# A change to a kernel

A Trainium2 kernel in Tile for eight cores. Each change is traced through the code before it is run; then its result is given, and at the end why.

## The inputs

From the reference program:

~~~python
kernel_name = 'mk_recurrent_d1_jaxref_r8_4da4af'
~~~

The reference program's inputs, by name, type and shape, before any split over the cores:

~~~text
L0_attn_x: bfloat16 [8, 512, 128]
L0_attn_Wkqv: bfloat16 [4, 128, 384]
L0_attn_Wm1: bfloat16 [4, 128, 256]
L0_attn_bm1: bfloat16 [4, 256]
L0_attn_Wm2: bfloat16 [4, 128, 128]
L0_attn_bm2: bfloat16 [4, 128]
L0_attn_gn_g: bfloat16 [4, 128]
L0_attn_gn_b: bfloat16 [4, 128]
L0_attn_Wf1: bfloat16 [4, 128, 256]
L0_attn_bf1: bfloat16 [4, 256]
L0_attn_Wf2: bfloat16 [4, 256, 128]
L0_attn_bf2: bfloat16 [4, 128]
L0_attn_ln_g: bfloat16 [4, 128]
L0_attn_ln_b: bfloat16 [4, 128]
L0_ffn_gate_w: bfloat16 [128, 8]
L0_ffn_w1: bfloat16 [8, 128, 512]
L0_ffn_b1: bfloat16 [8, 512]
L0_ffn_w2: bfloat16 [8, 512, 128]
L0_ffn_b2: bfloat16 [8, 128]
~~~

## The kernel

This version passes the check below.

~~~python
import numpy as np
import ml_dtypes
import concourse.bass as bass
import concourse.tile as tile
from concourse import mybir
from contextlib import ExitStack
BF = mybir.dt.bfloat16
FH = mybir.dt.float16
F32 = mybir.dt.float32
AF = mybir.ActivationFunctionType
OP = mybir.AluOpType
AX = mybir.AxisListType
L, S, D, NT, E = 4, 512, 128, 4, 8
ZS = 1.0 / 256.0
PS = 1.0 / 256.0
def input_shard_spec():
    return {"L0_attn_x": (("core_a", "core_b", "hbm"), None, None)}
def kernel(tc: tile.TileContext, ins: dict, outs: list) -> None:
    nc = tc.nc
    out = outs[0]
    V, A, P, T = nc.vector, nc.scalar, nc.gpsimd, nc.tensor
    eye = np.eye(128, dtype=np.float32)
    one = np.ones((128, 128), np.float32)
    tok = np.arange(512, dtype=np.float32).reshape(4, 128).T
    rn_np = (1.0 + np.sqrt(tok)) * np.sqrt(128.0) * ZS
    desc_np = np.tile(np.arange(8, 0, -1, dtype=np.float32)[None, :], (128, 4))
    cf_np = np.concatenate([rn_np, np.full((128, 4), -0.5), np.full((128, 4), 1e-5), desc_np], 1).astype(np.float32)
    blob = np.concatenate(
        [
            eye.astype(ml_dtypes.bfloat16).view(np.uint16),
            eye.astype(np.float16).view(np.uint16),
            (np.triu(one) * ZS).astype(np.float16).view(np.uint16),
            np.ascontiguousarray(cf_np).view(np.uint16),
        ],
        1,
    )
    c_d = nc.inline_tensor(np.ascontiguousarray(blob).view(np.float32), name="c_d")
    EPSM = float(1e-5 * PS * PS)
    with ExitStack() as es:
        cp = es.enter_context(tc.sbuf_pool(name="const", bufs=1))
        wk = es.enter_context(tc.sbuf_pool(name="work", bufs=2))
        sm = es.enter_context(tc.sbuf_pool(name="small", bufs=4))
        dr = es.enter_context(tc.tile_pool(name="dr", bufs=1, space=bass.MemoryType.DRAM))
        ps = es.enter_context(tc.psum_pool(name="ps", bufs=4))
        pz = es.enter_context(tc.psum_pool(name="pz", bufs=1))
        pm = es.enter_context(tc.psum_pool(name="pm", bufs=3))
        def pst(shape, dt=F32, name="c"):
            return ps.tile(shape, dt, tag="c", name=name)
        def pmt(shape, dt=F32, name="m"):
            return pm.tile(shape, dt, tag="m", name=name)
        misc = pz.tile([128, 256], F32, name="misc")
        X = cp.tile([128, 4, 128], BF, name="X")
        x_d = ins["L0_attn_x"][0]
        nc.sync.dma_start(out=X[:], in_=x_d.rearrange("(t p) d -> p t d", p=128))
        cst = cp.tile([128, blob.shape[1] // 2], F32, name="cst")
        nc.sync.dma_start(out=cst[:], in_=c_d[:])
        wkqv = [cp.tile([128, n, 384], BF, name=f"wkqv{n}") for n in (1, L - 1)]
        wm1 = [cp.tile([128, n, 256], BF, name=f"wm1{n}") for n in (1, L - 1)]
        wkqv_d = ins["L0_attn_Wkqv"].rearrange("l d f -> d l f")
        wm1_d = ins["L0_attn_Wm1"].rearrange("l d f -> d l f")
        nc.sync.dma_start(out=wkqv[0][:], in_=wkqv_d[:, 0:1, :])
        nc.sync.dma_start(out=wm1[0][:], in_=wm1_d[:, 0:1, :])
        R = cp.tile([128, 128], BF, name="R")
        rows, NR = {}, 40
        names = ["L0_attn_gn_g", "L0_attn_gn_b", "L0_attn_bf2", "L0_attn_ln_g", "L0_attn_ln_b", "L0_attn_bm2"]
        def param_rows(nms, eng):
            for nm in nms:
                r = 8 + 4 * names.index(nm)
                eng.dma_start(out=R[r : r + 4, :], in_=ins[nm][:, :])
                rows[nm] = r
        param_rows(names[3:], nc.sync)
        nc.sync.dma_start(out=R[32:40, :], in_=ins["L0_attn_bf1"].rearrange("l (h d) -> (l h) d", d=128))
        gw = cp.tile([128, 8], BF, name="gw")
        nc.sync.dma_start(out=gw[:], in_=ins["L0_ffn_gate_w"][:, :])
        XP = cp.tile([128, 4, 128], BF, name="XP")
        nc.sync.dma_start(out=XP[:], in_=x_d.rearrange("(p k) d -> p k d", k=4))
        wm2 = cp.tile([128, L, 128], BF, name="wm2")
        nc.sync.dma_start(out=wm2[:], in_=ins["L0_attn_Wm2"].rearrange("l d f -> d l f"))
        wf1 = cp.tile([128, L, 256], BF, name="wf1")
        nc.sync.dma_start(out=wf1[:], in_=ins["L0_attn_Wf1"].rearrange("l d f -> d l f"))
        wf2 = cp.tile([128, L, 2, 128], BF, name="wf2")
        nc.sync.dma_start(out=wf2[:], in_=ins["L0_attn_Wf2"].rearrange("l (h p) d -> p l h d", p=128))
        lgB = cp.tile([128, L, 128], BF, name="lgB")
        nc.sync.dma_start(out=lgB[:], in_=ins["L0_attn_ln_g"][:, :].partition_broadcast(128))
        lbB = cp.tile([128, L, 128], BF, name="lbB")
        nc.sync.dma_start(out=lbB[:], in_=ins["L0_attn_ln_b"][:, :].partition_broadcast(128))
        nc.sync.dma_start(out=wkqv[1][:], in_=wkqv_d[:, 1:L, :])
        nc.sync.dma_start(out=wm1[1][:], in_=wm1_d[:, 1:L, :])
        w1 = cp.tile([128, E, 128, 4], BF, name="w1")
        nc.sync.dma_start(out=w1[:].rearrange("p e f c -> p e (f c)"), in_=ins["L0_ffn_w1"].rearrange("e d f -> d e f"))
        w2 = cp.tile([128, E, 4, 128], BF, name="w2")
        nc.sync.dma_start(out=w2[:].rearrange("p e c d -> p e (c d)"), in_=ins["L0_ffn_w2"].rearrange("e (p c) d -> p e (c d)", p=128))
        b1r = cp.tile([8, 128, 4], BF, name="b1r")
        b2r = cp.tile([8, 128], BF, name="b2r")
        nc.sync.dma_start(out=b1r[:].rearrange("e f c -> e (f c)"), in_=ins["L0_ffn_b1"][:, :])
        nc.sync.dma_start(out=b2r[:], in_=ins["L0_ffn_b2"][:, :])
        identb = cst[:, 0:64].bitcast(BF)
        ident, upper = cst[:, 64:128].bitcast(FH), cst[:, 128:192].bitcast(FH)
        cf = cst[:, 192:236]
        rn, nhalf, epst = cf[:, 0:4], cf[:, 4:8], cf[:, 8:12]
        desc = cf[:, 12:44].rearrange("p (t e) -> p t e", e=8)
        onesb = cp.tile([128, 128], BF, name="onesb")
        invN = cp.tile([128, 128], BF, name="invN")
        inv128 = cp.tile([128, 128], BF, name="inv128")
        cent = cp.tile([128, 128], FH, name="cent")
        ones1_t = cp.tile([1, 256], FH, name="ones1")
        epsc_t = cp.tile([1, 1], FH, name="epsc")
        ones1, epsc = ones1_t[:], epsc_t[:]
        first = len(nc.cur_bb.bb.instructions)
        es.enter_context(nc.allow_low_precision(reason="rounded for the ones matmul either way"))
        wide = cp.tile([128, 256], BF, name="wide")
        V.memset(wide[:], 0.0)
        V.memset(epsc, float(np.sqrt(128 * 1e-5)))
        warm = cp.tile([1, 1], FH, name="warm")
        A.activation(out=warm[:], in_=epsc, func=AF.Gelu)
        V.memset(ones1, 1.0)
        V.memset(onesb[:], 1.0)
        V.memset(invN[:], 1.0 / 65536.0)
        V.memset(inv128[:], 1.0 / 128.0)
        P.dma_start(out=R[0:8, :], in_=ins["L0_attn_bm1"].rearrange("l (h d) -> (l h) d", d=128))
        param_rows(names[:3], P)
        def rsqrt(dst, src, n):
            P.tensor_tensor(out=dst, in0=src, in1=nhalf[:, 0:n], op=OP.pow)
        NB = [2]
        jobs, clock, banks = [], [0], [0, 0]
        class Job:
            def __init__(self, stages, deps=(), rel=None):
                self.stages, self.deps, self.rel = stages, list(deps), rel
                self.at, self.last, self.eng = 0, -1, None
                jobs.append(self)
            def step(self, budget):
                eng, cost, fn = self.stages[self.at][:3]
                need = self.stages[self.at][3:]
                if budget is None:
                    for d in need:
                        while d.at < len(d.stages):
                            d.step(None)
                else:
                    if any(d.at < len(d.stages) or d.last == clock[0] for d in need):
                        return False
                    if budget.get(eng, 0) < 0.5 * cost:
                        return False
                    if self.at and self.eng != eng and self.last == clock[0]:
                        return False
                    if not self.at:
                        if any(d.at < len(d.stages) or d.last == clock[0] for d in self.deps):
                            return False
                        if self.rel is not None and banks[0] >= NB[0]:
                            return False
                    budget[eng] -= cost
                if not self.at and self.rel is not None:
                    banks[0] += 1
                fn()
                if self.at == self.rel:
                    if budget is None:
                        banks[0] -= 1
                    else:
                        banks[1] += 1
                self.last, self.eng = clock[0], eng
                self.at += 1
                return True
        def fill(keep=True, **budget):
            clock[0] += 1
            banks[:] = [banks[0] - banks[1], 0]
            for jb in list(jobs):
                while jb.at < len(jb.stages) and jb.step(budget):
                    pass
                if jb.at == len(jb.stages):
                    jobs.remove(jb)
            if keep:
                pulse(int(budget.get("T", 0) / 0.107))
        def force(jb):
            while jb.at < len(jb.stages):
                while not jb.at and jb.rel is not None and banks[0] - banks[1] >= NB[0]:
                    o = next(o for o in jobs if o.rel is not None and 0 < o.at <= o.rel)
                    o.step(None)
                jb.step(None)
        def flush():
            while jobs:
                fill(T=9, V=9, A=9, P=9, keep=False)
        def pulse(n):
            for _ in range(n):
                T.matmul(misc[:, 0:256], lhsT=wide[:, 0:128], rhs=wide[:], start=True, stop=True)
        PT = cp.tile([128, 40], F32, name="PT")
        bmA = cp.tile([128, L], F32, name="bmA")
        bmG = cp.tile([128, L], F32, name="bmG")
        bmS = cp.tile([128, L], F32, name="bmS")
        ngn = cp.tile([128, L], F32, name="ngn")
        gbm = cp.tile([128, L], F32, name="gbm")
        def params():
            pt_ps = pmt([128, 64], BF, "pt_ps")
            T.transpose(pt_ps[:, 0:NR], R[0:NR, :], identb[0:NR, 0:NR])
            V.tensor_copy(out=PT[:, 0:NR], in_=pt_ps[:, 0:NR])
        def params2():
            V.tensor_scalar(out=bmG[:], in0=PT[:, 1:8:2], scalar1=0.5, scalar2=None, op0=OP.mult)
            V.tensor_scalar(out=bmA[:], in0=PT[:, 0:8:2], scalar1=PS, scalar2=None, op0=OP.mult)
        def params3():
            g = PT[:, rows["L0_attn_gn_g"] : rows["L0_attn_gn_g"] + 4]
            V.tensor_scalar(out=bmS[:], in0=PT[:, rows["L0_attn_bm2"] : rows["L0_attn_bm2"] + 4], scalar1=PS, scalar2=None, op0=OP.mult)
            V.tensor_scalar(out=ngn[:], in0=g, scalar1=-1.0, scalar2=None, op0=OP.mult)
            V.tensor_tensor(out=gbm[:], in0=g, in1=bmS[:], op=OP.mult)
        def par(nm, i):
            return PT[:, rows[nm] + i : rows[nm] + i + 1]
        AT, W1f, W2h, Wbar, Wf2c = ([None] * L for _ in range(5))
        tmp = {}
        def prep_a(l):
            def t(i):
                def f():
                    if i == 0:
                        tmp["tpw", l] = pmt([128, 3, 128], BF, "tpw")
                    T.transpose(tmp["tpw", l][:, i, :], wkqv[l > 0][:, max(l - 1, 0), i * 128 : (i + 1) * 128], identb)
                return f
            def ev():
                tmp["wT", l] = wk.tile([128, 3, 128], BF, name="wT")
                A.activation(out=tmp["wT", l][:], in_=tmp["tpw", l][:], func=AF.Copy)
            def f1():
                tmp["fold", l] = pmt([128, 384], F32, "fold")
                wT = tmp["wT", l]
                T.matmul(tmp["fold", l][:, 0:128], lhsT=wT[:, 1, :], rhs=wT[:, 0, :], start=True, stop=True)
            def f2():
                T.matmul(tmp["fold", l][:, 128:384], lhsT=tmp["wT", l][:, 2, :], rhs=wm1[l > 0][:, max(l - 1, 0), :], start=True, stop=True)
            def ev2():
                fw = cp.tile([128, 384], FH, name=f"fw{l}")
                A.activation(out=fw[:], in_=tmp["fold", l][:], func=AF.Copy)
                AT[l], W1f[l] = fw[:, 0:128], fw[:, 128:384]
            return [("T", 0.1, t(0)), ("T", 0.1, t(1)), ("T", 0.1, t(2)), ("A", 0.37, ev), ("T", 0.1, f1), ("T", 0.2, f2), ("A", 0.37, ev2)]
        def prep_b1(l):
            def h2_():
                h2 = W2h[l] = cp.tile([128, 128], BF, name=f"w2h{l}")
                ws = tmp["ws", l] = cp.tile([128, 1], F32, name=f"ws{l}")
                A.activation(out=h2[:], in_=wm2[:, l, :], func=AF.Copy, scale=0.5, accum_out=ws[:])
            def wb_():
                wb = Wbar[l] = cp.tile([128, 128], BF, name=f"wb{l}")
                A.activation(out=wb[:], in_=invN[:], func=AF.Copy, scale=tmp["ws", l][:])
            return [("A", 0.25, h2_), ("A", 0.25, wb_)]
        b2c = cp.tile([128, L, 2], BF, name="b2c")
        gbb = cp.tile([128, L], F32, name="gbb")
        bfr = cp.tile([128, L, 2], F32, name="bfr")
        def params4():
            r2, rg, rm = (rows["L0_attn_" + n] for n in ("bf2", "gn_b", "bm2"))
            V.tensor_copy(out=b2c[:, :, 0], in_=PT[:, r2 : r2 + 4])
            V.tensor_tensor(out=gbb[:], in0=PT[:, rg : rg + 4], in1=PT[:, r2 : r2 + 4], op=OP.add)
            V.tensor_scalar(out=b2c[:, :, 1], in0=PT[:, rm : rm + 4], scalar1=PS, scalar2=None, op0=OP.mult)
        def params5():
            bp = pmt([128, 8], F32, "bp")
            for l in range(L):
                for h in range(2):
                    T.matmul(bp[:, 2 * l + h : 2 * l + h + 1], lhsT=wf1[:, l, h * 128 : h * 128 + 128], rhs=b2c[:, l, 0:1], start=True, stop=True)
            V.tensor_tensor(out=bfr[:].rearrange("p l h -> p (l h)"), in0=PT[:, 32:40], in1=bp[:], op=OP.subtract)
        def prep_b2(l):
            def rs_(h):
                def f():
                    if h == 0:
                        tmp["rs", l] = cp.tile([128, 2], F32, name=f"rs{l}")
                    junk = wk.tile([128, 128], BF, name="junk")
                    A.activation(out=junk[:], in_=wf2[:, l, h, :], func=AF.Copy, scale=-1.0 / 128, accum_out=tmp["rs", l][:, h : h + 1])
                return f
            def wc_(h):
                def f():
                    if h == 0:
                        Wf2c[l] = cp.tile([128, 2, 128], FH, name=f"wf2c{l}")
                    A.activation(out=Wf2c[l][:, h, :], in_=wf2[:, l, h, :], func=AF.Identity, bias=tmp["rs", l][:, h : h + 1])
                return f
            return [("A", 0.25, rs_(0)), ("A", 0.25, rs_(1)), ("A", 0.25, wc_(0)), ("A", 0.25, wc_(1))]
        def now(stages):
            for _, _, f in stages:
                f()
        def stats(x, name, ts):
            m = cp.tile([128, len(ts), 2], F32, name=f"mv{name}")
            sts = [sm.tile([128, 6], F32, name="st0") for _ in ts]
            for k, t in enumerate(ts):
                V.bn_stats(out=sts[k][:], in_=x[:, t, :])
            for k, t in enumerate(ts):
                V.bn_aggr(out=m[:, k, :], in_=sts[k][:])
            v = sm.tile([128, 4], F32, name="ve0")[:, 0 : len(ts)]
            V.tensor_tensor(out=v, in0=m[:, :, 1], in1=epst[:, 0 : len(ts)], op=OP.add)
            r = cp.tile([128, len(ts)], F32, name=f"rstd{name}")
            rsqrt(r[:], v, len(ts))
            return m, r
        def new_h(eng):
            h = wk.tile([128, 4, 132], FH, name="htok")
            eng.memset(h[:, :, 128:129], 1.0)
            return h
        pulse(14)
        pa0 = prep_a(0)
        now(pa0[:4])
        pulse(3)
        now(pa0[4:])
        htok = new_h(V)
        xnT = cp.tile([128, 512], FH, name="xnT")
        mr = [stats(X, f"a{hf}", (2 * hf, 2 * hf + 1)) for hf in range(2)]
        V.tensor_scalar(out=cent[:], in0=ident, scalar1=-1.0 / 128.0, scalar2=None, op0=OP.add)
        for hf in range(2):
            mv0, rstd0 = mr[hf]
            tp = pst([128, 2, 128], FH, "tp")
            for k in range(2):
                t = 2 * hf + k
                V.tensor_scalar(out=htok[:, t, 0:128], in0=X[:, t, :], scalar1=mv0[:, k, 0:1], scalar2=rstd0[:, k : k + 1], op0=OP.subtract, op1=OP.mult)
                T.transpose(tp[:, k, :], htok[:, t, 0:128], ident)
            A.activation(out=xnT[:, hf * 256 : hf * 256 + 256], in_=tp[:].rearrange("p t d -> p (t d)"), func=AF.Copy)
        mvp, rstdp = stats(XP, "p", (0, 1, 2, 3))
        xT = cp.tile([128, 512], BF, name="xT")
        xnP = cp.tile([128, 512], FH, name="xnP")
        lg = cp.tile([128, 4, 8], F32, name="lg")
        dd = cp.tile([128, 4, 8], F32, name="dd")
        m8 = cp.tile([128, 4, 8], F32, name="m8")
        sel = cp.tile([128, 4, 8], F32, name="sel")
        selb = cp.tile([128, 8, 4], BF, name="selb")
        sT32 = cp.tile([32, 128], BF, name="sT32")
        sd = dr.tile([8, 512], BF, name="sd")
        selB = cp.tile([128, 8, 512], BF, name="selB")
        sel8 = cp.tile([8, 512], BF, name="sel8")
        te = cp.tile([128, 4, 8], F32, name="te")
        dn = cp.tile([128, 4, 8], F32, name="dn")
        cw = cp.tile([128, 4], F32, name="cw")
        hcw = cp.tile([128, 4], F32, name="hcw")
        xm = cp.tile([128, 8, 512], FH, name="xm")
        hm = cp.tile([128, 4, 512], FH, name="hm")
        yacc = cp.tile([128, 4, 128], F32, name="yacc")
        ff = cp.tile([128, 4, 128], F32, name="ff")
        gg = cp.tile([128, 4, 128], F32, name="gg")
        xo = cp.tile([128, 4, 128], F32, name="xo")
        G1 = cp.tile([128, 2, 128], F32, name="G1")
        X1 = cp.tile([128, 2, 128], F32, name="X1")
        HL = cp.tile([128, 4, 128], F32, name="HL")
        HB = cp.tile([128, 4, 128], F32, name="HB")
        B4 = [128, 4, 8]
        def route_t():
            xp = tmp["xp"] = pmt([128, 4, 128], BF, "xp")
            for t in range(4):
                T.transpose(xp[:, t, :], XP[:, t, :], identb)
        def route_x():
            A.activation(out=xT[:], in_=tmp["xp"][:].rearrange("p t d -> p (t d)"), func=AF.Copy)
        def route_l():
            lp = tmp["lp"] = pmt([128, 5, 8], F32, "lp")
            for t in range(4):
                T.matmul(lp[:, t, :], lhsT=xT[:, t * 128 : (t + 1) * 128], rhs=gw[:], start=True, stop=True)
            T.matmul(lp[:, 4, :], lhsT=onesb[:], rhs=gw[:], start=True, stop=True)
        def route_g():
            lp = tmp["lp"]
            gsum = sm.tile([128, 8], F32, name="gsum")
            V.tensor_copy(out=gsum[:], in_=lp[:, 4, :])
            nm = sm.tile([128, 4], F32, name="nm")
            V.tensor_scalar(out=nm[:], in0=mvp[:, :, 0], scalar1=-1.0, scalar2=None, op0=OP.mult)
            for t in range(4):
                V.scalar_tensor_tensor(out=lg[:, t, :], in0=gsum[:], scalar=nm[:, t : t + 1], in1=lp[:, t, :], op0=OP.mult, op1=OP.add)
        def route_m():
            lm = sm.tile([128, 4], F32, name="lm")
            V.tensor_reduce(out=lm[:], in_=lg[:], axis=AX.X, op=OP.max)
            V.tensor_tensor(out=dd[:], in0=lg[:], in1=lm[:].unsqueeze(2).to_broadcast(B4), op=OP.subtract)
            V.scalar_tensor_tensor(out=m8[:], in0=dd[:], scalar=0.0, in1=desc, op0=OP.is_ge, op1=OP.mult)
            fm = sm.tile([128, 4], F32, name="fm")
            V.tensor_reduce(out=fm[:], in_=m8[:], axis=AX.X, op=OP.max)
            V.tensor_tensor(out=selb[:].rearrange("p e t -> p t e"), in0=m8[:], in1=fm[:].unsqueeze(2).to_broadcast(B4), op=OP.is_equal)
            V.tensor_tensor(out=sel[:], in0=m8[:], in1=fm[:].unsqueeze(2).to_broadcast(B4), op=OP.is_equal)
        def route_s():
            tmp["sp_"] = pmt([32, 128], BF, "sp_")
            T.transpose(tmp["sp_"][:], selb[:].rearrange("p e t -> p (e t)"), identb)
        def route_d():
            V.tensor_copy(out=sT32[:], in_=tmp["sp_"][:])
            nc.sync.dma_start(out=sd[:, :].rearrange("e (t p) -> (e t) p", p=128), in_=sT32[:])
            nc.sync.dma_start(out=selB[:], in_=sd[:, :].partition_broadcast(128))
            nc.sync.dma_start(out=sel8[:], in_=sd[:, :])
            V.tensor_tensor(out=dd[:], in0=dd[:], in1=rstdp[:].unsqueeze(2).to_broadcast(B4), op=OP.mult)
        def route_e():
            A.activation(out=te[:], in_=dd[:], func=AF.Tanh, scale=0.5)
        def route_w():
            V.tensor_scalar(out=dn[:], in0=te[:], scalar1=-1.0, scalar2=1.0, op0=OP.mult, op1=OP.add)
            V.reciprocal(out=dn[:], in_=dn[:])
            V.scalar_tensor_tensor(out=dn[:], in0=te[:], scalar=1.0, in1=dn[:], op0=OP.add, op1=OP.mult)
            V.tensor_reduce(out=cw[:], in_=dn[:], axis=AX.X, op=OP.add)
            V.reciprocal(out=cw[:], in_=cw[:])
            V.tensor_scalar(out=hcw[:], in0=cw[:], scalar1=0.5, scalar2=None, op0=OP.mult)
        def route_p():
            P.tensor_copy(out=xnP[:].rearrange("d (k p) -> d k p", k=4), in_=xnT[:].rearrange("d (p k) -> d k p", k=4))
        def moe_xm(e):
            eng, key, cost = (V, "V", 0.34) if e < 5 else (P, "P", 1.1)
            return [(key, cost, lambda: eng.tensor_tensor(out=xm[:, e, :], in0=xnP[:], in1=selB[:, e, :], op=OP.mult))]
        EO = [5, 0, 6, 1, 2, 7, 3, 4]
        def moe_w1(c, jx):
            k = ("hp", c)
            def mm(e):
                def f():
                    if e == EO[0]:
                        tmp[k] = pmt([128, 512], F32, "hp")
                    if e < 0:
                        T.matmul(tmp[k][:], lhsT=b1r[:, :, c], rhs=sel8[:], start=False, stop=True)
                    else:
                        T.matmul(tmp[k][:], lhsT=w1[:, e, :, c], rhs=xm[:, e, :], start=(e == EO[0]), stop=False)
                return f
            ev = lambda: A.activation(out=hm[:, c, :], in_=tmp[k][:], func=AF.Gelu)
            return [("T", 0.23, mm(e), jx[e]) for e in EO] + [("T", 0.23, mm(-1))] + [("A", 0.48, ev)]
        def moe_w2(e):
            key = ("yp", e)
            def mm(t, c):
                def f():
                    if (t, c) == (0, 0):
                        tmp[key] = pmt([128, 4, 128], F32, "yp")
                    T.matmul(tmp[key][:, t, :], lhsT=hm[:, c, t * 128 : (t + 1) * 128], rhs=w2[:, e, c, :], start=(c == 0), stop=(c == 3))
                return f
            def ev():
                if e == 0:
                    V.tensor_copy(out=yacc[:], in_=tmp[key][:])
                else:
                    V.copy_predicated(yacc[:], sel[:, :, e].unsqueeze(2).to_broadcast([128, 4, 128]).bitcast(mybir.dt.uint32), tmp[key][:])
            return [("T", 0.06, mm(t, c)) for t in range(4) for c in range(4)] + [("V", 0.6, ev)]
        def moe_b2(hf):
            key = ("e", hf)
            def b():
                tmp[key] = pmt([128, 2, 128], F32, "bp2")
                for k in range(2):
                    t = 2 * hf + k
                    T.matmul(tmp[key][:, k, :], lhsT=sel8[:, t * 128 : (t + 1) * 128], rhs=b2r[:], start=True, stop=True)
            def c():
                V.tensor_copy(out=ff[:, 2 * hf : 2 * hf + 2, :], in_=tmp[key][:])
            return [("T", 0.13, b), ("V", 0.34, c)]
        def moe_h(dst, row):
            def f():
                P.tensor_tensor(out=dst[:], in0=row[:, L - 1, :].unsqueeze(1).to_broadcast([128, 4, 128]), in1=hcw[:].unsqueeze(2).to_broadcast([128, 4, 128]), op=OP.mult)
            return [("P", 1.2, f)]
        def moe_end(hf):
            ts = slice(2 * hf, 2 * hf + 2)
            def f():
                V.tensor_tensor(out=ff[:, ts, :], in0=yacc[:, ts, :], in1=ff[:, ts, :], op=OP.add)
            def th(k):
                def g():
                    t = 2 * hf + k
                    if k == 0:
                        tmp["tg", hf] = cp.tile([128, 2, 128], F32, name=f"tg{hf}")
                    A.activation(out=tmp["tg", hf][:, k, :], in_=ff[:, t, :], func=AF.Tanh, scale=hcw[:, t : t + 1])
                return g
            def g2():
                V.scalar_tensor_tensor(out=gg[:, ts, :], in0=tmp["tg", hf][:], scalar=1.0, in1=ff[:, ts, :], op0=OP.add, op1=OP.mult)
            return [("V", 0.34, f), ("A", 0.3, th(0)), ("A", 0.3, th(1)), ("V", 0.34, g2)]
        def queue_jobs():
            Job([("V", 0.8, route_w)])
            for l in range(1, L):
                preps[l] = [Job(prep_a(l), rel=6)]
            for l in (1, 2):
                preps[l] += [Job(prep_b1(l)), Job(prep_b2(l))]
        def queue_moe():
            NB[0] = 3
            jx = [Job(moe_xm(e)) for e in range(E)]
            j1 = [Job(moe_w1(c, jx), rel=9) for c in range(4)]
            preps[3] += [Job(prep_b1(3)), Job(prep_b2(3))]
            jb = [Job(moe_h(HL, lgB)), Job(moe_h(HB, lbB))] + [Job(moe_b2(hf), deps=j1[:2], rel=1) for hf in range(2)]
            j2 = [Job(moe_w2(e), deps=j1, rel=16) for e in range(E)]
            for hf in range(2):
                ends.append(Job(moe_end(hf), deps=j2 + jb))
        fin, preps, ends = {}, {}, []
        def evac(eng, dst, src):
            if eng is A:
                A.activation(out=dst, in_=src, func=AF.Copy)
            else:
                V.tensor_copy(out=dst, in_=src)
        def layer(l, hT, htok):
            last = l == L - 1
            for jb in preps.get(l, ()):
                force(jb)
            HS = [slice(0, 256), slice(256, 512)]
            TS = [slice(t * 128, t * 128 + 128) for t in range(4)]
            qT = wk.tile([128, 512], FH, name="qT")
            for hf in range(2):
                qp = pst([128, 256], F32, "qp")
                T.matmul(qp[:], lhsT=AT[l], rhs=hT[:, HS[hf]], start=True, stop=True)
                evac(A if hf == 0 else V, qT[:, HS[hf]], qp[:])
                if l == 0:
                    pulse(2)
            Hp = pst([128, 3, 129], F32, "Hp")
            Hs = wk.tile([128, 3, 132], FH, name="Hs")
            sT = wk.tile([128, 4, 128], FH, name="sT")
            zs = wk.tile([128, 4, 128], FH, name="zs")
            rT = wk.tile([128, 512], FH, name="rT")
            hb = wk.tile([128, 512], FH, name="hb")
            def gram(c, t):
                T.matmul(Hp[:, c, :], lhsT=htok[:, t, 0:128], rhs=htok[:, t, 0:129], start=(t == 0), stop=(t == c))
            sps = []
            def score(hf):
                sp = pst([128, 260], F32, "sp")
                sps.append(sp)
                for k in range(2):
                    t = 2 * hf + k
                    T.matmul(sp[:, k * 128 : k * 128 + 128], lhsT=hT[:, TS[t]], rhs=qT[:, TS[t]], start=True, stop=True)
                V.tensor_tensor(out=sT[:, 2 * hf : 2 * hf + 2, :], in0=sp[:, 0:256].rearrange("p (k i) -> p k i", k=2), in1=upper.unsqueeze(1).to_broadcast([128, 2, 128]), op=OP.mult)
            for c, t in ((0, 0), (1, 0), (1, 1), (2, 0), (2, 1)):
                gram(c, t)
            score(0)
            gram(2, 2)
            A.activation(out=Hs[:, :, 0:129], in_=Hp[:], func=AF.Copy, scale=ZS)
            score(1)
            if l == 0:
                route_t()
                params()
                route_x()
            else:
                fill(T=0.5, V=0.34, A=0.3)
            if l:
                for hf in range(2):
                    P.tensor_scalar(out=hb[:, HS[hf]], in0=hT[:, HS[hf]], scalar1=gbb[:, l : l + 1], scalar2=None, op0=OP.add)
            if l == 0:
                route_p()
            tq = sps[1][:, 256:260]
            zps = [None, None]
            def zmm(o, t, c0, c1):
                if t:
                    T.matmul(o, lhsT=qT[:, TS[t]], rhs=Hs[:, t - 1, c0:c1], start=True, stop=False)
                T.matmul(o, lhsT=sT[:, t, :], rhs=htok[:, t, c0:c1], start=(t == 0), stop=True)
            def zmain(hf):
                zps[hf] = pst([128, 256], F32, "zp")
                for k in range(2):
                    zmm(zps[hf][:, k * 128 : k * 128 + 128], 2 * hf + k, 0, 128)
            def zevac(hf):
                evac(A, zs[:, 2 * hf : 2 * hf + 2, :], zps[hf][:, 0:256].rearrange("p (k e) -> p k e", k=2))
            zmain(0)
            zevac(0)
            for t in range(4):
                zmm(tq[:, t : t + 1], t, 128, 129)
            cc = sm.tile([128, 4], F32, name="cc")
            c1_ = sm.tile([128, 4], F32, name="c1")
            V.tensor_tensor(out=c1_[:], in0=tq, in1=rn, op=OP.max)
            V.scalar_tensor_tensor(out=cc[:], in0=tq, scalar=-1.0, in1=c1_[:], op0=OP.mult, op1=OP.max)
            rc = sm.tile([128, 4], F32, name="rc")
            V.reciprocal(out=rc[:], in_=cc[:])
            zmain(1)
            zevac(1)
            dgs = [wk.tile([128, 128], FH, name="dg", bufs=4) for _ in range(4)]
            for t in range(4):
                V.tensor_scalar(out=dgs[t][:], in0=ident, scalar1=rc[:, t : t + 1], scalar2=None, op0=OP.mult)
            if l == 0:
                params2()
                now(prep_b2(0)[:2])
                now(prep_b1(0))
            fill(T=0.6 if l else 0.8, A=0.55)
            for hf in range(2):
                rp = pst([128, 2, 128], F32, "rp")
                for k in range(2):
                    t = 2 * hf + k
                    T.matmul(rp[:, k, :], lhsT=zs[:, t, :], rhs=dgs[t][:], start=True, stop=True)
                evac(A if hf == 0 else V, rT[:, HS[hf]], rp[:].rearrange("p k i -> p (k i)"))
            if l == 0:
                params3()
                params4()
                for hf in range(2):
                    P.tensor_scalar(out=hb[:, HS[hf]], in0=hT[:, HS[hf]], scalar1=gbb[:, l : l + 1], scalar2=None, op0=OP.add)
                route_l()
                route_g()
                queue_jobs()
                fill(T=0.5)
            else:
                fill(T=0.5, V=0.68, P=3.0, A=0.27)
            pp = wk.tile([128, 512], FH, name="pp")
            pab = sm.tile([128, 2], BF, name="pab")
            eab = sm.tile([128, 2], BF, name="eab")
            gps, aps, mps, ths, abs_ = [], [], [], [], []
            for hf in range(2):
                for lst, h in ((aps, 0), (gps, 1)):
                    o = pst([128, 256], F32, "ga")
                    T.matmul(o[:], lhsT=W1f[l][:, h * 128 : h * 128 + 128], rhs=rT[:, HS[hf]], start=True, stop=True)
                    lst.append(o)
                ab = wk.tile([128, 256], FH, name="ab")
                A.activation(out=ab[:], in_=aps[hf][:], func=AF.Identity, bias=bmA[:, l : l + 1], scale=PS)
                th = wk.tile([128, 256], FH, name="th")
                A.activation(out=th[:], in_=gps[hf][:], func=AF.Tanh, bias=bmG[:, l : l + 1], scale=0.5)
                ths.append(th)
                abs_.append(ab)
            for hf in range(2):
                w = wk.tile([128, 256], FH, name="w")
                V.scalar_tensor_tensor(out=w[:], in0=gps[hf][:], scalar=PT[:, 2 * l + 1 : 2 * l + 2], in1=abs_[hf][:], op0=OP.add, op1=OP.mult)
                V.scalar_tensor_tensor(out=pp[:, HS[hf]], in0=ths[hf][:], scalar=1.0, in1=w[:], op0=OP.add, op1=OP.mult, accum_out=pab[:, hf : hf + 1])
            fill(T=1.2, A=0.5 if l else 0.8)
            mm = None
            for hf in range(2):
                mp = pst([128, 256], F32, "mp")
                mps.append(mp)
            fps = [pst([128, 260], F32, "fp")]
            mm = fps[0][:, 256:258]
            for hf in range(2):
                mp = mps[hf]
                T.matmul(mp[:], lhsT=W2h[l][:], rhs=pp[:, HS[hf]], start=True, stop=True)
                if hf == 0:
                    fill(T=0.3, **({"V": 0.34, "A": 0.48} if l else {}))
                sq = wk.tile([128, 256], BF, name="sq")
                A.activation(out=sq[:], in_=mp[:], func=AF.Square, bias=bmS[:, l : l + 1], accum_out=eab[:, hf : hf + 1])
            T.matmul(mm[:, 0:1], lhsT=inv128[:], rhs=b2c[:, l, 1:2], start=True, stop=False)
            for k in range(2):
                T.matmul(mm[:, 0:1], lhsT=Wbar[l][:], rhs=pab[:, k : k + 1], start=False, stop=(k == 1))
            if l == 0:
                route_m()
            ms = sm.tile([128, 2], F32, name="ms")
            V.tensor_copy(out=ms[:, 0:1], in_=mm[:, 0:1])
            V.tensor_scalar(out=ms[:, 1:2], in0=ms[:, 0:1], scalar1=ms[:, 0:1], scalar2=EPSM, op0=OP.mult, op1=OP.subtract)
            mg = sm.tile([128, 1], F32, name="mg")
            V.tensor_scalar(out=mg[:], in0=ms[:, 0:1], scalar1=ngn[:, l : l + 1], scalar2=gbm[:, l : l + 1], op0=OP.mult, op1=OP.add)
            if l == 0:
                fill(T=0.6)
                route_s()
            else:
                fill(T=0.6)
            for hf in range(2):
                T.matmul(mm[:, 1:2], lhsT=invN[:], rhs=eab[:, hf : hf + 1], start=(hf == 0), stop=(hf == 1))
            vv = sm.tile([128, 1], F32, name="vv")
            V.tensor_scalar(out=vv[:], in0=mm[:, 1:2], scalar1=ms[:, 1:2], scalar2=None, op0=OP.subtract)
            rr = sm.tile([128, 1], F32, name="rr")
            rsqrt(rr[:], vv[:], 1)
            if l == 0:
                now(prep_b2(0)[2:])
            us = []
            for hf in range(2):
                u = wk.tile([128, 256], F32, name="u")
                A.activation(out=u[:], in_=mps[hf][:], func=AF.Identity, bias=mg[:], scale=par("L0_attn_gn_g", l))
                us.append(u)
            if l == 0:
                route_d()
                params5()
            if l == 0:
                route_e()
                fill(T=0.8)
            else:
                fill(T=0.9, V=0.68, A=0.55)
            y = wk.tile([128, 512], FH, name="y")
            gl = [wk.tile([128, 512], FH, name=f"gl{h}") for h in range(2)]
            nh = new_h(P) if not last else None
            hTn = wk.tile([128, 512], FH, name="hT") if not last else None
            dps, rss = [], []
            def dmm(hf):
                dp = dps[hf]
                for k in range(2):
                    t = 2 * hf + k
                    sl = slice(t, 512, 4) if last else TS[t]
                    T.matmul(dp[:, k, 0:128], lhsT=y[:, sl], rhs=cent[:], start=True, stop=False)
                    T.matmul(dp[:, k, 0:128], lhsT=gl[0][:, sl], rhs=Wf2c[l][:, 0, :], start=False, stop=False)
                    T.matmul(dp[:, k, 0:128], lhsT=gl[1][:, sl], rhs=Wf2c[l][:, 1, :], start=False, stop=True)
            def dsq(hf):
                ve = sm.tile([128, 2], F32, name="ve")
                for k in range(2):
                    sq = wk.tile([128, 129], BF, name="sq2")
                    A.activation(out=sq[:], in_=dps[hf][:, k, :], func=AF.Square, scale=float(1.0 / np.sqrt(128.0)), accum_out=ve[:, k : k + 1])
                rs = sm.tile([128, 2], F32, name="rsd")
                rsqrt(rs[:], ve[:], 2)
                rss.append(rs)
            for hf in range(2):
                V.scalar_tensor_tensor(out=y[:, HS[hf]], in0=us[hf][:], scalar=rr[:], in1=hb[:, HS[hf]], op0=OP.mult, op1=OP.add)
            for hf in range(2):
                for h in range(2):
                    fp = (fps.pop() if fps else pst([128, 256], F32, "fp"))[:, 0:256]
                    T.matmul(fp, lhsT=wf1[:, l, h * 128 : (h + 1) * 128], rhs=y[:, HS[hf]], start=True, stop=True)
                    A.activation(out=gl[h][:, HS[hf]], in_=fp, func=AF.Gelu, bias=bfr[:, l, h : h + 1])
            for hf in range(2):
                dp = pst([128, 2, 129], F32, "dp")
                dps.append(dp)
                for k in range(2):
                    T.matmul(dp[:, k, 128:129], lhsT=ones1[:, 0:128], rhs=epsc, start=True, stop=True)
            if last:
                fill(T=0.7, V=1.4)
                fill(keep=False, V=9, A=0.6)
                fill(keep=False, V=9, A=0.6)
                for hf in range(2):
                    dmm(hf)
                    dsq(hf)
            else:
                fill(T=0.3, V=1.4, P=0.6)
                dmm(0)
                dsq(0)
                fill(T=0.3)
                dmm(1)
                dsq(1)
            if last:
                while ends[0].at < len(ends[0].stages):
                    fill(keep=False, T=9, V=9, A=9, P=9)
                h0, h1 = slice(0, 2), slice(2, 4)
                def scaled(hf, f):
                    for k in range(2):
                        t = 2 * hf + k
                        V.scalar_tensor_tensor(out=xo[:, t, :], in0=dps[hf][:, k, 0:128], scalar=rss[hf][:, k : k + 1], in1=f[:, t, :], op0=OP.mult, op1=OP.mult)
                V.tensor_tensor(out=G1[:], in0=gg[:, h0, :], in1=HL[:, h0, :], op=OP.mult)
                V.tensor_tensor(out=X1[:], in0=gg[:, h0, :], in1=HB[:, h0, :], op=OP.mult)
                P.tensor_tensor(out=X1[:], in0=X1[:], in1=XP[:, h0, :], op=OP.add)
                scaled(0, G1)
                flush()
                scaled(1, HL)
                P.tensor_tensor(out=xo[:, h1, :], in0=xo[:, h1, :], in1=HB[:, h1, :], op=OP.add)
                V.tensor_tensor(out=fin["mine"][0][:], in0=xo[:, h0, :], in1=X1[:], op=OP.add)
                V.tensor_tensor(out=xo[:, h1, :], in0=xo[:, h1, :], in1=gg[:, h1, :], op=OP.mult)
                V.tensor_tensor(out=fin["mine"][1][:], in0=xo[:, h1, :], in1=XP[:, h1, :], op=OP.add)
                return None, None
            fill(T=0.8, V=0.68, A=1.2)
            lgp, lbp = par("L0_attn_ln_g", l), par("L0_attn_ln_b", l)
            for hf in range(2):
                hs2 = slice(2 * hf, 2 * hf + 2)
                xg = wk.tile([128, 2, 128], FH, name="xg")
                V.tensor_tensor(out=xg[:], in0=dps[hf][:, :, 0:128], in1=rss[hf][:].unsqueeze(2).to_broadcast([128, 2, 128]), op=OP.mult)
                tp = pst([128, 2, 128], FH, "tp")
                for k in range(2):
                    T.transpose(tp[:, k, :], xg[:, k, :], ident)
                tf = tp[:].rearrange("p t d -> p (t d)")
                xq = wk.tile([128, 2, 128], FH, name="xq")
                V.tensor_tensor(out=xq[:], in0=xg[:], in1=lgB[:, l, :].unsqueeze(1).to_broadcast([128, 2, 128]), op=OP.mult)
                if hf == 0:
                    A.activation(out=hTn[:, HS[hf]], in_=tf, func=AF.Identity, bias=lbp, scale=lgp)
                else:
                    V.tensor_scalar(out=hTn[:, HS[hf]], in0=tf, scalar1=lgp, scalar2=lbp, op0=OP.mult, op1=OP.add)
                if hf == 0 and l:
                    fill(T=0.3)
                P.tensor_tensor(out=nh[:, hs2, 0:128], in0=xq[:], in1=lbB[:, l, :].unsqueeze(1).to_broadcast([128, 2, 128]), op=OP.add)
            if l == 0:
                queue_moe()
                fill(T=0.5, P=3.3, A=0.4)
            else:
                fill(T=0.3, A=0.55)
            return hTn, nh
        fin["mine"] = [cp.tile([128, 2, 128], BF, name=f"mine{i}") for i in range(2)]
        hT = xnT
        for l in range(L):
            hT, htok = layer(l, hT, htok)
        prev = {}
        for i in list(nc.cur_bb.bb.instructions)[first:]:
            if i.engine not in [e.engine for e in (V, A, P, T)]:
                continue
            if i.engine in prev:
                tc.add_manual_dep(i, prev[i.engine], mybir.DependencyInfo(mybir.DependencyClass.NoSync, mybir.DependencyReason.DATA), reason="order")
            prev[i.engine] = i.name
        mine = fin["mine"]
        every = [cp.tile([128, 8, 256], BF, name=f"every{i}") for i in range(2)]
        with tc.collective(replica_groups=[list(range(8))], shared_outs=[every[0][:], every[1][:]], sems=2) as cc:
            for i in range(2):
                cc.remote_dma_broadcast_einops(every[i][:], mine[i][:].rearrange("p t d -> p (t d)"), remote_sem=cc.sems[i], repeat="R p f -> S p R f")
            for i in range(2):
                cc.wait_inc(cc.sems[i], 16, acquire=[every[i][:]])
        for i in range(2):
            nc.sync.dma_start(
                out=out[:, :, :].rearrange("r (p k) d -> p r k d", k=4)[:, :, 2 * i : 2 * i + 2, :],
                in_=every[i][:].rearrange("p r (k d) -> p r k d", d=128),
            )
~~~

## The check

Each version is built for the chip and then run in the instruction-level simulator with its race detector on. The run must end, and the outputs must be finite and agree with the reference within bounds. A version can fail by a data race, a semaphore race, a deadlock, NaN or inf, wrong values, a read of memory that it has not written, or a refusal by the build. The simulator fills memory that was never written with NaN and refuses most reads of bytes that still belong to an earlier tile. Tile gives a tile its slot at its first write; tiles of one tag take their slots in the order in which the code first writes them, while other ready work may be reordered; a deadlock over slots is found when the kernel is built. The race detector takes semaphore waits and drains, with what follows from them, as order. Queue order serves between TensorE's matmuls and transposes, except in the row-tile case below; on another engine it does not order a compute instruction's write after an earlier compute instruction's read, whatever the distance. It also counts as data races, when nothing orders them, two engines on one PSUM bank and 32-partition quadrant, reads included; two matmuls from different row tiles of one tiling mode into one bank and quadrant; and two Pool instructions in which different Q7 cores both read or both write the same 16 partitions, the cores being counted from each operand's start partition. A wait on an engine's compute instruction covers its earlier compute instructions. Most reads of SBUF or PSUM bytes last written under another tensor's name are refused, padding included.

## Change 1, to the kernel above

~~~diff
--- before.py
+++ after.py
@@ -623,20 +623,21 @@
             hTn = wk.tile([128, 512], FH, name="hT") if not last else None
             dps, rss = [], []
             def dmm(hf):
-                dp = dps[hf]
+                dp = pst([128, 2, 128], F32, "dp")
+                dps.append(dp)
                 for k in range(2):
                     t = 2 * hf + k
                     sl = slice(t, 512, 4) if last else TS[t]
-                    T.matmul(dp[:, k, 0:128], lhsT=y[:, sl], rhs=cent[:], start=True, stop=False)
-                    T.matmul(dp[:, k, 0:128], lhsT=gl[0][:, sl], rhs=Wf2c[l][:, 0, :], start=False, stop=False)
-                    T.matmul(dp[:, k, 0:128], lhsT=gl[1][:, sl], rhs=Wf2c[l][:, 1, :], start=False, stop=True)
+                    T.matmul(dp[:, k, :], lhsT=y[:, sl], rhs=cent[:], start=True, stop=False)
+                    T.matmul(dp[:, k, :], lhsT=gl[0][:, sl], rhs=Wf2c[l][:, 0, :], start=False, stop=False)
+                    T.matmul(dp[:, k, :], lhsT=gl[1][:, sl], rhs=Wf2c[l][:, 1, :], start=False, stop=True)
             def dsq(hf):
                 ve = sm.tile([128, 2], F32, name="ve")
                 for k in range(2):
-                    sq = wk.tile([128, 129], BF, name="sq2")
+                    sq = wk.tile([128, 128], BF, name="sq2")
                     A.activation(out=sq[:], in_=dps[hf][:, k, :], func=AF.Square, scale=float(1.0 / np.sqrt(128.0)), accum_out=ve[:, k : k + 1])
                 rs = sm.tile([128, 2], F32, name="rsd")
-                rsqrt(rs[:], ve[:], 2)
+                P.tensor_scalar(out=rs[:], in0=ve[:], scalar1=1e-5, scalar2=-0.5, op0=OP.add, op1=OP.pow)
                 rss.append(rs)
             for hf in range(2):
                 V.scalar_tensor_tensor(out=y[:, HS[hf]], in0=us[hf][:], scalar=rr[:], in1=hb[:, HS[hf]], op0=OP.mult, op1=OP.add)
@@ -645,11 +646,6 @@
                     fp = (fps.pop() if fps else pst([128, 256], F32, "fp"))[:, 0:256]
                     T.matmul(fp, lhsT=wf1[:, l, h * 128 : (h + 1) * 128], rhs=y[:, HS[hf]], start=True, stop=True)
                     A.activation(out=gl[h][:, HS[hf]], in_=fp, func=AF.Gelu, bias=bfr[:, l, h : h + 1])
-            for hf in range(2):
-                dp = pst([128, 2, 129], F32, "dp")
-                dps.append(dp)
-                for k in range(2):
-                    T.matmul(dp[:, k, 128:129], lhsT=ones1[:, 0:128], rhs=epsc, start=True, stop=True)
             if last:
                 fill(T=0.7, V=1.4)
                 fill(keep=False, V=9, A=0.6)
~~~

### Trace

1. The diff, hunk by hunk.
 - `dmm`: the `dp` tile (PSUM pool `ps`, tag "c", 4 buffers) is now created and appended to `dps` inside `dmm`, with shape [128, 2, 128] in place of [128, 2, 129]. The three matmuls write `dp[:, k, :]` instead of `dp[:, k, 0:128]`.
 - `dsq`: `sq2` shrinks from 129 to 128 columns (pool `work`, 2 buffers). `rs` now comes from `P.tensor_scalar` with immediates 1e-5 (add) and -0.5 (pow), where it was `rsqrt(rs[:], ve[:], 2)`.
 - The loop that created both `dp` tiles and filled column 128 from `ones1` and `epsc` is deleted.
 - No semaphore is named; Tile creates them all.

2. Indices of `dps`. Is `dps[hf]` the right tile everywhere? `dps` starts empty in each call of `layer`. For l = 0, 1, 2 the order is `dmm(0)`, `dsq(0)`, `fill(T=0.3)`, `dmm(1)`, `dsq(1)`. `dmm(0)` appends index 0, `dsq(0)` reads `dps[0]`, `dmm(1)` appends index 1, `dsq(1)` reads `dps[1]`. For l = 3 the loop calls `dmm(hf)` then `dsq(hf)` for hf = 0, 1, with the same indices. The later readers, `xg` and `scaled`, come after both. No index is used before its append, and the fills run jobs that never touch `dps`.

3. Slots of tag "c". Two `mps` tiles and the [128, 260] `fp` precede; then come three more `fp` tiles, `dp0`, `dp1`, and for l < 3 two `tp`. The deleted loop stood right after the `fp` loop, and between there and the creation of `dp0` only `fill` runs; `dmm(0)` and `dsq(0)`, which also precede `dp1`, take no slot of tag "c" but `dp0`'s. The jobs of `fill` take PSUM through `pmt`, and `pulse` writes `misc`; neither uses tag "c". So the first-write order stays fp, fp, fp, fp, dp0, dp1, tp, tp.
 Can `dp0` wait for ever? With four slots it needs an earlier tile back. The `mps` tiles end with the `u` activations, and each `fp` ends with its Gelu. All of those precede `dmm(0)` in the code, hence on the ACT chain made by the "order" dependences. The Gelus need `y`, the bias `bfr` and the `fp` matmuls, all of which come earlier in the code. `dp1` needs one more freed slot, again from a Gelu, not from `dp0`. The first `tp` can use a slot of a third or fourth `fp`, and needs no later one. The first writes only move later, past fills, so no cycle appears.

4. Do the fills now ahead of the `dp` first write form a cycle? For l = 3, `fill(T=0.7, V=1.4)` and two `fill(keep=False, V=9, A=0.6)` precede `dmm`. Their matmuls and evacuations use `pm` slots, whose release rests on V or A evacuations of those same jobs. None of these reads `dp`. In the old order the two tiny matmuls stood ahead of the fills and used only `ones1`, `epsc` and the slot, so nothing in the fills depended on them either.

5. PSUM extents. `[128, 2, 128]` F32 is 2 × 128 × 4 = 1024 bytes per partition, inside one 2048-byte bank; before it was 1032. The pools still take 4 + 1 + 3 = 8 banks. `dp[:, k, :]` is 128 columns, the width of `cent[:]` and of `Wf2c[l][:, h, :]`.

6. Accumulation bits. The Trainium skill's PSUM page says a matmul with `first_mm` clears the written bits of the whole bank over the quadrants written, without touching data. Does the start of k = 1 spoil k = 0? For k = 0 the matmuls are start, middle, stop on columns 0–127. Only then does k = 1 start on columns 128–255. The k = 0 group is complete, so losing its bits leaves its sums standing. The middle matmuls of k = 1 find the bits of their own columns set by their own start. The groups do not interleave.
 The removed matmuls had put a start on columns 128 and 257 earlier. With them gone, is any column left unwritten? The tile has 256 columns and each is written by a `start=True` matmul, so the later reads of 128 columns per k are all covered.

7. Readers of `dp`. `dsq` reads `dps[hf][:, k, :]`, formerly 129 wide and now 128, into `sq[:]` of shape [128, 128]. The shapes match; an unaltered 129-wide `sq` would not have. `xg` reads `dps[hf][:, :, 0:128]`, the whole tile now, and `scaled` reads `dps[hf][:, k, 0:128]`. No remaining line mentions column 128.

8. Bank conflicts. `dsq(0)` has ACT reading `dp0` while TensorE goes on to `dmm(1)` in `dp1`. Both tiles are live, so they hold different banks. Within `dp0`, ACT's two squares follow all six matmuls in the code, and Tile tracks dependences on the bank. VectorE's read in `xg` or `scaled` uses `rss[hf]`, which needs P's write of `rs`, which needs both `ve` columns from ACT. So ACT and VectorE do not meet in that bank.

9. Is epsilon still there, and once? Before, column 128 held `ones1` (1.0, one contraction row) times `epsc` = sqrt(128 · 1e-5) ≈ 0.0358. Its square scaled by 1/128 adds 1e-5 to `ve`. Now `ve` is the sum over 128 columns of (x/sqrt(128))², the plain variance of the centred row, and the new line computes (ve + 1e-5)^-0.5. That is the same function apart from fp16 rounding of `epsc`. The order add then pow is given by `op0=OP.add, op1=OP.pow` with `scalar1=1e-5, scalar2=-0.5`.

10. Legality of the new Pool instruction. Its operands are `rs` and `ve`, [128, 2] F32 from the SBUF pool `small`; neither is PSUM, which the skill denies to GpSimd. Pool `tensor_scalar` already stands in the kernel with a pointer scalar and add (`hb`), and pow on Pool stands as `tensor_tensor` in `rsqrt`. Fused two-op `tensor_scalar` with immediates appears on V. The combination of pow as a second op with immediates on Pool is new; the Trainium skill does not say whether it is refused. Nothing printed forbids it; this remains the one unproved point. With base ≥ 1e-5 there is no zero or negative base, so no NaN.

11. Pool neighbours and ordering. For `dsq(0)` and `dsq(1)` the P instructions write separate `rs` tiles of tag "rsd" and read separate `ve` tiles, four buffers each. Both operands start at partition 0, so every Q7 core serves its own 16 partitions. The input now comes from `ve` alone, where `nhalf` was also read. Both `ve` columns are written by `accum_out` before, under that name. Two `rs` per layer over four buffers means reuse two layers later, with dependences by Tile.

12. Leftovers. `ones1` is still memset but has no reader; this unread write, to a tile of its own, is harmless here. `epsc` is still read by the warm Gelu. The manual order loop walks whatever instructions exist, so removed matmuls leave no dangling name.

13. Weighing. Slot order, bits, extents and arithmetic all close. The riskiest new access is the squares' read of `dps[hf][:, k, :]`, closed by `T.matmul(dp[:, k, :], ..., start=True, ...)` covering all 128 columns. The residual doubt is the builder's view of pow in a Pool `tensor_scalar`, with no line against it. The forecast is a pass.

Verdict before the run: it passes the check (chance of passing: 90 in 100).

### Result

The version was refused by the build.

~~~text
AssertionError: tensor_scalar on nc.gpsimd: op0=add and op1=pow must each be one of bypass, add, subtract, mult, max, min, is_equal, is_gt, is_ge, is_le, is_lt, the Pool engine's TENSOR_SCALAR op set (neuron-cc: NCC_IXCG966 "Instruction engine check failed (Pool)"; a bit-vector op pair is a Vector-engine-only form there, NCC_IBIR766). not_equal and the bit-vector ops run on nc.vector.tensor_scalar; divide, pow, mod and abs_max on neither engine's tensor_scalar
~~~

## Trying a fix

The build refuses a `tensor_scalar` on `nc.gpsimd` with `op0=add` and `op1=pow`. That is the line that change 1 put into `dsq`, `P.tensor_scalar(out=rs[:], in0=ve[:], scalar1=1e-5, scalar2=-0.5, op0=OP.add, op1=OP.pow)`. Step 10 left this form as an unproved point; the message settles it. Add is in Pool's set and pow is not, and it says that neither engine's `tensor_scalar` takes pow, so moving the line to `V` would not help. A repair can add 1e-5 once, since column 128 no longer supplies it, and then take the power as `rsqrt` does, by `tensor_tensor` with `nhalf`. The columns of `epst` hold 1e-5, so a Pool `tensor_tensor` can add it. The kernel's other Pool `tensor_scalar` lines, both for `hb`, only add.

~~~diff
--- before.py
+++ after.py
@@ -638,5 +638,6 @@
                     A.activation(out=sq[:], in_=dps[hf][:, k, :], func=AF.Square, scale=float(1.0 / np.sqrt(128.0)), accum_out=ve[:, k : k + 1])
                 rs = sm.tile([128, 2], F32, name="rsd")
-                P.tensor_scalar(out=rs[:], in0=ve[:], scalar1=1e-5, scalar2=-0.5, op0=OP.add, op1=OP.pow)
+                P.tensor_tensor(out=ve[:], in0=ve[:], in1=epst[:, 0:2], op=OP.add)
+                rsqrt(rs[:], ve[:], 2)
                 rss.append(rs)
             for hf in range(2):
~~~

Both Pool forms already stand in the passing kernel: an in-place F32 add for `X1`, and pow in `rsqrt`. All operands are [128, 2] F32 in SBUF from partition 0, so each Q7 core keeps its partitions. The new risk is the write of `ve` after ACT's `accum_out` and its read by the next Pool instruction, which Tile orders. No space is added. A fault hidden behind the refusal, in the moved `dp` tiles, remains possible but unlikely. Chance of passing: 93 in 100.

The patched version passed the check.

The run confirms that the refusal is gone and that an add and a power, each in its own Pool `tensor_tensor`, pass the check; the patched version was not run on a chip. The in-place add for `X1` has F32 only in `X1`, since `XP` is BF; the in-place Pool add of `HB` into `xo` is the one with F32 operands throughout. The patch cures the fault for the check. It keeps the 128-column `dp` tiles made inside `dmm`, the narrower `sq2` and epsilon added on Pool. It gives up the single fused Pool instruction, reads `nhalf` again and now reads `epst` in `dsq`. No other printed line needs mending.

## Why change 1 failed

An op set belongs to one instruction on one engine, and each op slot of a fused instruction must stay within it. The rule comes from the build's message. Before the change these lines were protected by their form: `rsqrt` takes the power with `P.tensor_tensor(out=dst, in0=src, in1=nhalf[:, 0:n], op=OP.pow)`, another instruction whose exponent is a tensor, and epsilon came from column 128 of `dp`, so no `tensor_scalar` was needed.

On a chip. The build refuses this version, so no program exists and nothing reaches a chip.

The trace in hindsight. Step 10 reached the deciding line and left it as an unproved point. It wrote "Nothing printed forbids it; this remains the one unproved point", and step 13 then carried that to a pass at 90. It put together three facts that do not combine: Pool `tensor_scalar` with `add` in `hb`, pow on Pool as `tensor_tensor`, and fused two-op `tensor_scalar` on `V`. Step 4 also miscounts: the deleted loop issued four tiny matmuls, two in each `dp` tile, not two. Its conclusion does not depend on the number.

The printed code offered a sign. Every `pow` in the passing kernel goes through `rsqrt`, which keeps `nhalf`, a constant operand of -0.5, where an immediate in `tensor_scalar` would have been simpler. No `tensor_scalar` there, on `P` or `V`, uses `pow`. The sign is not a proof; the exact op set had to be known.

The recounts in steps 3, 5 and 6 hold: the slot order of tag "c", 1024 against 1032 bytes, 8 banks, columns 128 and 257. The trace named no second fault, and the patched version, which keeps the moved and narrowed `dp` tiles, showed none.

To carry over. When a change moves an op into another instruction, check each of `op0` and `op1` against that instruction's own op set on that engine: `pow` passing in a Pool `tensor_tensor` says nothing about `tensor_scalar`, which the build refuses with `pow` on Pool and, by its message, on `nc.vector` too.
